# A change to a kernel

A Trainium2 kernel in raw Bass for eight cores. Each change is traced through the code before it is run; then its result is given, and at the end why.

## The inputs

From the reference program:

~~~python
kernel_name = 'mk_seq_postln_d1_jaxref_1024_44a54b'
def setup_inputs(seed: int = 0):
    np.random.seed(seed)
    _w = jnp.asarray
    def _L0_attn_setup():
        import jax, jax.numpy as jnp
        import numpy as np
        import math
        B, T, D = (4, 2048, 1024)
        H = 16
        HD = D // H
        LAT = 128
        ROPE = 32
        EPS = 1e-06
        def rms_norm(x, g):
            rms = jnp.sqrt(jnp.mean(x * x, axis=-1, keepdims=True) + EPS)
            return g * (x / rms)
        key = jax.random.key(seed)
        ks = jax.random.split(key, 7)
        s = lambda fan_in: 1.0 / math.sqrt(fan_in)
        x = jax.random.normal(ks[0], (B, T, D), dtype=jnp.float32)
        Wq = jax.random.normal(ks[1], (D, D), dtype=jnp.float32) * s(D)
        Wkv = jax.random.normal(ks[2], (D, LAT), dtype=jnp.float32) * s(D)
        Wk = jax.random.normal(ks[3], (LAT, H * ROPE), dtype=jnp.float32) * s(LAT)
        Wv = jax.random.normal(ks[4], (LAT, H * (HD - ROPE)), dtype=jnp.float32) * s(LAT)
        Wo = jax.random.normal(ks[5], (D, D), dtype=jnp.float32) * s(D)
        q_g = jnp.ones((HD,), dtype=jnp.float32)
        k_g = jnp.ones((ROPE,), dtype=jnp.float32)
        return {'x': x, 'Wq': Wq, 'Wkv': Wkv, 'Wk': Wk, 'Wv': Wv, 'Wo': Wo, 'q_g': q_g, 'k_g': k_g}
    _L0_attn_in = _L0_attn_setup()
    def _L0_ffn_setup():
        import jax, jax.numpy as jnp
        import numpy as np
        HIDDEN = 1024
        INNER = 4096
        def _weight_quant(w):
            scale = 1.0 / jnp.clip(jnp.mean(jnp.abs(w)), 1e-05)
            wq = jnp.clip(jnp.round(w * scale), -1.0, 1.0) / scale
            return w + jax.lax.stop_gradient(wq - w)
        def _act_quant(x):
            scale = 127.0 / jnp.clip(jnp.max(jnp.abs(x), axis=-1, keepdims=True), 1e-05)
            xq = jnp.clip(jnp.round(x * scale), -128.0, 127.0) / scale
            return x + jax.lax.stop_gradient(xq - x)
        def _bitlinear(x, w):
            return jnp.einsum('bsi,oi->bso', _act_quant(x), _weight_quant(w))
        key = jax.random.key(seed)
        k0, k1, k2, k3 = jax.random.split(key, 4)
        x = jax.random.normal(k0, (4, 2048, HIDDEN), dtype=jnp.float32)
        w_gate = jax.random.normal(k1, (INNER, HIDDEN), dtype=jnp.float32) / np.sqrt(HIDDEN)
        w_up = jax.random.normal(k2, (INNER, HIDDEN), dtype=jnp.float32) / np.sqrt(HIDDEN)
        w_down = jax.random.normal(k3, (HIDDEN, INNER), dtype=jnp.float32) / np.sqrt(INNER)
        return {'x': x, 'w_gate': w_gate, 'w_up': w_up, 'w_down': w_down}
    _L0_ffn_in = _L0_ffn_setup()
    _d = {
        "L0_attn_x": _L0_attn_in["x"],
        "L0_attn_Wq": _L0_attn_in["Wq"],
        "L0_attn_Wkv": _L0_attn_in["Wkv"],
        "L0_attn_Wk": _L0_attn_in["Wk"],
        "L0_attn_Wv": _L0_attn_in["Wv"],
        "L0_attn_Wo": _L0_attn_in["Wo"],
        "L0_attn_q_g": _L0_attn_in["q_g"],
        "L0_attn_k_g": _L0_attn_in["k_g"],
        "L0_ffn_w_gate": _L0_ffn_in["w_gate"],
        "L0_ffn_w_up": _L0_ffn_in["w_up"],
        "L0_ffn_w_down": _L0_ffn_in["w_down"],
    }
    _x0 = _d["L0_attn_x"]
    _d["L0_attn_x"] = jax.random.normal(jax.random.fold_in(jax.random.key(seed), 1), (4, 4096, 1024), dtype=_x0.dtype)
    del _x0
    return _d
~~~

## The kernel

This version passes the check below. Parts that the changes do not touch are left out, as marked.

~~~python
import numpy as np
import concourse.bass as bass
import concourse.mybir as mybir
from contextlib import ExitStack
from concourse.bass_utils import run_bass_kernel_spmd
F32 = mybir.dt.float32
BF16 = mybir.dt.bfloat16
FP8 = mybir.dt.float8e4
I8 = mybir.dt.int8
AF = mybir.ActivationFunctionType
ALU = mybir.AluOpType
AX = mybir.AxisListType.X
MAGIC = float(np.float32(1.5 * 2 ** 23))
T = 4096
D = 1024
OWN = 2048
INNER = 4096
class Ctr:
    __slots__ = ("h", "v")
    def __init__(self, h):
        self.h = h
        self.v = 0
class Prog:
    ENGS = ("tensor", "vector", "scalar", "gpsimd", "sync")
    def __init__(self):
        self.q = {e: [] for e in self.ENGS}
        self.past = {e: {} for e in self.ENGS}
    def op(self, eng, fn, after=(), inc=None, n=1):
# ... lines 29 to 45 left out
        def runner(ops):
            def run(e):
                for fn, waits, inc in ops:
                    for h, v in waits:
                        e.wait_ge(h, v)
                    if fn is None:
                        continue
                    inst = fn(e)
                    if inc is not None:
                        inst.then_inc(inc[0], inc[1])
            return run
# ... lines 57 to 60 left out
class Ring:
    def __init__(self, bufs):
        self.bufs = list(bufs)
        self.free = [None] * len(self.bufs)
        self.held = [False] * len(self.bufs)
        self.i = 0
    def add(self, buf, tok):
        self.bufs.append(buf)
        self.free.append(tok)
        self.held.append(False)
    def take(self):
        for _ in self.bufs:
            k = self.i % len(self.bufs)
            self.i += 1
            if not self.held[k]:
                self.held[k] = True
                return k
        raise RuntimeError("no buffer is free")
    def give(self, k, tok):
        self.held[k] = False
        self.free[k] = tok
def build_nc():
    nc = bass.Bass("TRN2", target_bir_lowering=False)
    dx = nc.dram_tensor("xt", [8, 128, 4096], F32, kind="ExternalInput").ap()
    dxo = nc.dram_tensor("xo", [OWN, D], F32, kind="ExternalInput").ap()
    dwq = nc.dram_tensor("wq", [128, 8192], F32, kind="ExternalInput").ap()
    dwkv = nc.dram_tensor("wkv", [128, 1024], F32, kind="ExternalInput").ap()
    dwk = nc.dram_tensor("wk", [128, 512], F32, kind="ExternalInput").ap()
    dwv = nc.dram_tensor("wv", [128, 512], F32, kind="ExternalInput").ap()
    dwo = nc.dram_tensor("woef", [128, 4096], F32, kind="ExternalInput").ap()
    dwf = nc.dram_tensor("wffn", [24, 128, 4096], F32, kind="ExternalInput").ap()
    dgc = nc.dram_tensor("gcol", [128, 2], F32, kind="ExternalInput").ap()
    dgr = nc.dram_tensor("grow", [128, 64], F32, kind="ExternalInput").ap()
    dhf = nc.dram_tensor("hflag", [128, 1], F32, kind="ExternalInput").ap()
    dy = nc.dram_tensor("y", [OWN, D], F32, kind="ExternalOutput").ap()
    sW = nc.dram_tensor("scr_w", [24, 128, 1024], F32, kind="Internal").ap()
    sx1 = nc.dram_tensor("scr_x1", [OWN, D], F32, kind="Internal").ap()
    sxq = nc.dram_tensor("scr_xq", [OWN, D], BF16, kind="Internal").ap()
    P = Prog()
    es = ExitStack()
    with es:
        sem = lambda n: Ctr(es.enter_context(nc.semaphore(n)))
        cT, cA, cV, cG = sem("cT"), sem("cA"), sem("cV"), sem("cG")
        def pe(fn, after=(), sig=False):
            return P.op("tensor", fn, after, cT if sig else None)
        def act(fn, after=()):
            return P.op("scalar", fn, after, cA)
        def dve(fn, after=()):
            return P.op("vector", fn, after, cV)
        def pool(fn, after=()):
            return P.op("gpsimd", fn, after, cG)
        def dma(eng, out, in_, s, after=()):
            return P.op(eng, lambda e: e.dma_start(out=out, in_=in_), after, s, 16)
        def xpose(out, in_, s, after=()):
            return P.op("sync", lambda e: e.dma_start_transpose(out=out, in_=in_), after, s, 16)
        sb = lambda name, shape, dt: es.enter_context(nc.sbuf_tensor(name, shape, dt))
        psb = lambda name, shape, dt: es.enter_context(nc.psum_tensor(name, shape, dt))
# ... lines 118 to 121 left out
        epsc = sb("epsc", [128, 1], F32)
        gcol = sb("gcol_sb", [128, 2], F32)
        hflag = sb("hflag_sb", [128, 1], F32)
        gq = sb("gq", [128, 1], F32)
# ... lines 126 to 144 left out
        R = sb("R", [128, 17408], F32)
        S = sb("S", [128, 8192], F32)
        rv = lambda a, n: R[:, a:a + n]
        h0 = [rv(0, 4096), rv(4096, 4096)]
        hE = rv(8192, 2048).bitcast(BF16)
        NW = 4
        wbuf4 = [rv(10240 + 1024 * k, 1024) for k in range(NW)]
        wbuf = [w.bitcast(FP8) for w in wbuf4]
        hm = [rv(14336 + 512 * k, 512) for k in range(2)]
        hq = [rv(15360 + 512 * k, 512).bitcast(BF16) for k in range(2)]
        tg = [rv(16384 + 512 * k, 512) for k in range(2)]
        NF, KEEP = 7, 3
        fw = [rv(2048 * k, 2048) for k in range(NF)] + [rv(14336, 2048)]
        qb = sb("qb", [128, 2048], F32)
        fq4 = [qb[:, 512 * k:512 * k + 512] for k in range(3)]
        fq = [q.bitcast(FP8) for q in fq4]
        fi = qb[:, 1536:2048].bitcast(I8)
        junk = rv(14336, 1024).bitcast(BF16)
        kvT = [rv(15360 + 256 * k, 256).bitcast(BF16) for k in range(2)]
        wkv = rv(15872, 512).bitcast(BF16)
        wk = rv(16384, 256).bitcast(BF16)
        wv = rv(16640, 256).bitcast(BF16)
        onesf = rv(16896, 128)
        grow = rv(17024, 64)
        wq = S[:, 0:4096].bitcast(BF16)
        xt = [S[:, 4096:6144].bitcast(BF16), S[:, 6144:8192].bitcast(BF16)]
        xqT = [S[:, 1024 * k:1024 * k + 1024].bitcast(BF16) for k in range(2)]
        woef = S[:, 2048:4096].bitcast(BF16)
        r_t = [S[:, 4096:5120], sb("r_t1", [128, D], F32)[:]]
        n_t = S[:, 5120:6144]
# ... lines 175 to 180 left out
        ab = lambda name, shape, dt: att.enter_context(nc.sbuf_tensor(name, shape, dt))
        khat = ab("khat", [128, 4 * T], BF16)
        vtok = ab("vtok", [128, 32 * 512], BF16)
        qn = ab("qn", [128, 4 * OWN], BF16)
        NPT = 3
        PT = [ab(f"PT{k}", [128, 2048], BF16) for k in range(NPT)]
        sq = [PT[0][:, 512 * k:512 * k + 512] for k in range(4)]
        lnb = [PT[1][:, 1024 * k:1024 * k + 1024].bitcast(F32) for k in range(2)]
        rsb = [PT[2][:, 1024 * k:1024 * k + 1024].bitcast(F32) for k in range(2)]
        qS, qW, qWo = sem("qS"), sem("qW"), sem("qWo")
        dma("sync", gcol[:], dgc, qS)
        dma("sync", grow, dgr, qS)
        t_small = dma("sync", hflag[:], dhf, qS)
        dma("gpsimd", wkv, dwkv, qW)
        dma("gpsimd", wk, dwk, qW)
        t_w = dma("gpsimd", wv, dwv, qW)
        pool(lambda e: e.memset(mhalf[:], -0.5))
        t_eps = pool(lambda e: e.memset(epsc[:], 1e-6))
# ... lines 199 to 215 left out
        t = dve(lambda e: e.tensor_reduce(negM[:], grow[:, 0:32], AX, ALU.max,
                                          apply_absolute_value=True), [t])
        t_gq = dve(lambda e: e.tensor_scalar_mul(
            negM[:], negM[:], -1.01 * 0.125 * 8.0 * float(np.sqrt(32.0))), [t])
        qF = [sem(f"qF{k}") for k in range(NF + 1)]
        qFo = [sem(f"qFo{k}") for k in range(3)]
        wring = Ring([w[:] for w in ps_w])
        def f0_items(wi):
            return ([("sum", wi, j) for j in range(16)]
                    + [("keep", wi, j) for j in range(16 - KEEP, 16)]
                    + [("quant", wi, j) for j in range(16 - KEEP)])
        fill = [it for wi in range(3) for it in f0_items(wi)]
        order = [("x", 0, 0), ("x", 0, 1)] + [("wq", q, 0) for q in range(4)]
        for c5 in range(8):
            n = (7, 3)[c5 % 2]
            order += fill[:n]
            fill = fill[n:]
        order += fill
        loads = [it for it in order if it[0] != "keep"]
        n_main = order.index(("quant", 2, 0))
        n_mainl = loads.index(("quant", 2, 0))
        n_sums = order.index(("sum", 2, 15))
        def src_of(it):
            kind, a, b = it
            if kind == "x":
                return dx[a][:, b * 2048:b * 2048 + 2048]
            if kind == "wq":
                return dwq[:, a * 2048:a * 2048 + 2048]
            return dwf[8 * a + b // 2][:, (b % 2) * 2048:(b % 2) * 2048 + 2048]
        t_x, t_wq = [None] * 8, None
        xt_free = [None, None]
        t_wready = [[] for _ in range(3)]
        slots, slots2 = list(range(NF)), [NF]
        slot_of, t_ld, s_free = {}, {}, [None] * (NF + 1)
        t_fq = [None] * 3
        st = {"proj": False, "load": 0, "item": 0, "q": 0, "scl": None, "sum": [], "junk": None, "fi": None}
        def stream_prefetch():
            while st["load"] < len(loads):
                main = st["load"] < n_mainl
                free = slots if main else slots2
                if not free or not (main or st["proj"] and st["item"] > n_sums):
                    return
                k = free.pop(0)
                it = loads[st["load"]]
                t_ld[it] = dma("sync", fw[k], src_of(it), qF[k],
                               [s_free[k]] + ([] if main else t_proj + [st["junk"]]))
                slot_of[it] = k
                st["load"] += 1
        def stream_step():
            nonlocal t_wq
            if st["item"] >= len(order):
                return
            it = order[st["item"]]
            st["item"] += 1
# ... lines 270 to 278 left out
            elif kind == "wq":
                ww = wq[:, a * 2048:a * 2048 + 2048]
                t = t_wq = dve(lambda e, k=k, ww=ww: e.tensor_copy(ww, fw[k]), [t_ld[key]])
            elif kind == "sum":
                n = 16 * a + b
                if b % 3 == 0:
                    t = dve(lambda e, k=k, n=n: e.tensor_reduce(
                        wabs[:, n:n + 1], fw[k], AX, ALU.add, apply_absolute_value=True),
                        [t_ld[key]])
                else:
                    t = st["junk"] = act(lambda e, k=k, n=n: e.activation(
                        junk, fw[k], AF.Abs, accum_out=wabs[:, n:n + 1]),
# ... lines 291 to 306 left out
            else:
                o = st["q"] % 3
                st["q"] += 1
                t = dve(lambda e, k=k, a=a: e.tensor_scalar(
                    fi, fw[k], wscl[:, a:a + 1], -1.0, ALU.mult, ALU.max),
                    [t_ld[key], st["scl"], st["fi"]])
                t2 = st["fi"] = dve(lambda e, o=o: e.tensor_scalar(
                    fq[o], fi, 1.0, None, ALU.min, saturate=False), [t, t_fq[o]])
            if kind != "sum" or b < 16 - KEEP:
                s_free[k] = t
                if k < NF and st["load"] < n_mainl:
                    slots.append(k)
                elif k in (4, NF):
                    slots2.append(k)
            stream_prefetch()
            if kind in ("keep", "quant"):
                t_fq[o] = dma("sync", sW[8 * a + b // 2, :, (b % 2) * 512:(b % 2) * 512 + 512],
                              fq4[o], qFo[o], [t2])
                t_wready[a].append(t_fq[o])
        def stream_until(kind, a):
            while any(it[:2] == (kind, a) for it in order[st["item"]:]):
                stream_step()
        banks = Ring(sc4 + [ps_den[:], ps_pv[:]])
        def bank():
            k = banks.take()
            return k, banks.bufs[k]
        sq_free, n_sq = [None] * 4, [0]
        rs_free, n_rs = [None] * 2, [0]
        def squares(parts):
            res = []
            for (tt, pp) in parts:
                i = n_sq[0] % 4
                n_sq[0] += 1
                res.append((i, act(lambda e, i=i, pp=pp: e.activation(
                    sq[i], pp, AF.Square), [tt, sq_free[i]])))
            return res
        def inv_rms(t_sq, inv):
            b2, p2 = bank()
            for n, (i, tt) in enumerate(t_sq):
                t2 = pe(lambda e, i=i, n=n, p2=p2: e.matmul(
                    p2, bd32[:], sq[i], start=(n == 0), stop=(n == len(t_sq) - 1)),
                    [tt, banks.free[b2], t_const], n == len(t_sq) - 1)
            for i, tt in t_sq:
                sq_free[i] = t2
            k = n_rs[0] % 2
            n_rs[0] += 1
            t3 = act(lambda e, k=k, p2=p2: e.activation(
                lnb[k], p2, AF.Ln, bias=epsc[:, 0:1], scale=inv), [t2, t_eps])
            banks.give(b2, t3)
            t4 = act(lambda e, k=k: e.activation(rsb[k], lnb[k], AF.Exp, scale=-0.5),
                     [t3, rs_free[k]])
            return k, t4
        t_kv, t_last = [None] * 8, [None] * 8
        qXc = [sem("qXc0"), sem("qXc1")]
        def load_x(c5):
            t_x[c5] = dma("gpsimd", xt[c5 % 2], dx[c5], qXc[c5 % 2], [xt_free[c5 % 2]])
        def latent(c5):
            if c5 == 0:
                stream_until("x", 0)
            x, kb = xt[c5 % 2], kvT[c5 % 2]
            b, pb = bank()
            for c in range(8):
                t = pe(lambda e, c=c, x=x, pb=pb: e.matmul(
                    pb, wkv[:, c * 128:(c + 1) * 128], x[:, c * 512:(c + 1) * 512],
                    start=(c == 0), stop=(c == 7)),
                    [t_x[c5], t_w, banks.free[b]] if c == 0 else [], c == 7)
            t_kv[c5] = dve(lambda e, kb=kb, pb=pb: e.tensor_copy(kb, pb),
                           [t, t_last[c5 - 2] if c5 > 1 else None])
            banks.give(b, t_kv[c5])
            xt_free[c5 % 2] = t
        def queries(c5, gi):
            x = xt[c5 % 2]
            qs = []
            for half in range(2):
                b1, p1 = bank()
                cc = (2 * gi + half) * 128
                for c in range(8):
                    t1 = pe(lambda e, c=c, cc=cc, p1=p1: e.matmul(
                        p1, wq[:, c * D + cc:c * D + cc + 128],
                        x[:, c * 512:(c + 1) * 512], start=(c == 0), stop=(c == 7)),
                        [t_wq, t_x[c5], banks.free[b1]] if c == 0 else [], c == 7)
                qs.append((b1, p1, t1))
            xt_free[c5 % 2] = t1
            t_sq = squares([(q[2], q[1]) for q in qs])
            yield
            banks.give(qs[1][0], t_sq[1][1])
            k, t4 = inv_rms(t_sq, 1.0 / 64.0)
            yield
            co = (c5 // 2) * 2048 + gi * 512
            p1 = qs[0][1]
            rs_free[k] = ends["q"] = dve(lambda e: e.scalar_tensor_tensor(
                qn[:, co:co + 512], p1, gq[:, 0:1], rsb[k], ALU.mult, ALU.mult), [t4, t_gq])
            banks.give(qs[0][0], ends["q"])
        def keys_values(c5, hc):
            kb = kvT[c5 % 2]
            b1, p1 = bank()
            t1 = pe(lambda e: e.matmul(
                p1, wk[:, hc * 128:(hc + 1) * 128], kb, start=True, stop=True),
                [t_kv[c5], banks.free[b1]], True)
            t_sq = squares([(t1, p1)])
            b3, p3 = bank()
            t3 = t_last[c5] = pe(lambda e: e.matmul(
                p3, kb[:, hc * 128:(hc + 1) * 128], wv, start=True, stop=True),
                [banks.free[b3]], True)
            yield
            k, t4 = inv_rms(t_sq, 1.0 / 32.0)
            yield
            o = (4 * c5 + hc) * 512
            ends["v"] = act(lambda e: e.copy(vtok[:, o:o + 512], p3), [t3])
            banks.give(b3, ends["v"])
            co = hc * T + c5 * 512
            rs_free[k] = ends["k"] = dve(lambda e: e.tensor_mul(
                khat[:, co:co + 512], p1, rsb[k]), [t4])
            banks.give(b1, ends["k"])
        ends = {}
        old = None
        load_x(1)
        latent(0)
        stream_until("wq", 3)
        for c5 in range(8):
            jobs = [queries(c5, gi) for gi in range(4)] if c5 % 2 == 0 else []
            jobs += [keys_values(c5, hc) for hc in range(4)]
            for n, job in enumerate(jobs):
                next(job)
                if old:
                    next(old)
                if n % 5 != 4:
                    stream_step()
                if old:
                    next(old, None)
                old = job
                if n == len(jobs) - 2 and c5 < 7:
                    latent(c5 + 1)
                if c5 < 6 and n == (4 if c5 % 2 == 0 else 0):
                    if c5 % 2 == 0:
                        load_x(c5 + 2)
                    elif c5 > 0:
                        load_x(c5 + 2)
        next(old)
        next(old, None)
        t_khat, t_v, t_q = ends["k"], ends["v"], ends["q"]
        t_proj = [t_khat, t_v, t_q, (cT, cT.v), (cA, cA.v)]
        st["proj"] = True
        t_wo = dma("gpsimd", woef, dwo, qWo, t_proj)
        PSr = ps_sc.rearrange("p (j n) -> p j n", j=4)
        PTr = [p.rearrange("p (j n) -> p j n", j=4) for p in PT]
        pt_free = [list(t_proj) for _ in range(NPT)]
        sc_free = [list(t_proj) for _ in range(2)]
        den_free = pv_free = t_proj
        qXo, qX1s, qXqs = [sem("qXo0"), sem("qXo1")], sem("qX1s"), sem("qXqs")
        t_xo = [None] * 16
        t_x1s = [None] * 16
        t_xqs = [None] * 16
        t_outc = [None] * 4
        r_free = [list(t_proj), []]
        wo_pend = []
        ln_stores = []
        def layernorm_stats(src, p):
            tt = []
            for hh in range(2):
                tt.append(dve(lambda e, hh=hh: e.bn_stats(
                    st6[:, 12 * p + 6 * hh:12 * p + 6 * hh + 6], src[hh][0]), [src[hh][1]]))
            t1 = dve(lambda e: e.bn_aggr(mv[:, 4 * p:4 * p + 2], st6[:, 12 * p:12 * p + 12]), tt)
            t2 = pool(lambda e: e.tensor_scalar(mv[:, 4 * p + 3:4 * p + 4],
                                                mv[:, 4 * p + 1:4 * p + 2], 1e-5, None,
                                                ALU.add), [t1])
            return pool(lambda e: e.tensor_tensor(mv[:, 4 * p + 2:4 * p + 3],
                                                  mv[:, 4 * p + 3:4 * p + 4], mhalf[:],
                                                  ALU.pow), [t2])
        def load_xo(ti):
            t_xo[ti] = dma("sync", r_t[ti % 2], dxo[ti * 128:ti * 128 + 128, :], qXo[ti % 2],
                           r_free[ti % 2])
        def wo_ln1(ti):
# ... lines 480 to 496 left out
            def norm1():
                t_rs = layernorm_stats([state[0], state[1]], 0)
                state["n"] = dve(lambda e: e.tensor_scalar(
                    rt, rt, mv[:, 0:1], mv[:, 2:3], ALU.subtract, ALU.mult), [t_rs])
            def quant():
                t = dve(lambda e: e.tensor_reduce(sm[:, 0:1], rt, AX, ALU.max,
                                                  apply_absolute_value=True), [state["n"]])
                t = dve(lambda e: e.tensor_scalar_max(xsA[:, ti:ti + 1], sm[:, 0:1], 1e-5), [t])
                t = dve(lambda e: e.reciprocal(sm[:, 1:2], xsA[:, ti:ti + 1]), [t])
                t = dve(lambda e: e.tensor_scalar_mul(sm[:, 2:3], sm[:, 1:2], 127.0), [t])
                t1 = dve(lambda e: e.tensor_scalar(n_t, rt, sm[:, 2:3], MAGIC,
                                                   ALU.mult, ALU.add), [t])
                t2 = dve(lambda e: e.tensor_scalar(xq_t, n_t, MAGIC, 127.0,
                                                   ALU.subtract, ALU.min),
                         [t1, t_xqs[ti - 1] if ti else None])
                state["q"] = t2
            def store():
                t_x1s[ti] = dma("sync", sx1[ti * 128:ti * 128 + 128, :], rt, qX1s, [state["n"]])
                t_xqs[ti] = dma("sync", sxq[ti * 128:ti * 128 + 128, :], xq_t, qXqs,
                                [state["q"]])
                r_free[ti % 2] = [t_x1s[ti]]
                if ti + 2 < 16:
                    load_xo(ti + 2)
                ln_done[0] = ti + 1
            return [lambda: project(0), lambda: project(1), norm1, quant, None, store]
        def wo_step(n):
            while wo_pend and n:
                n -= 1
                w = wo_pend.pop(0)
                if w:
                    w()
                if not wo_pend:
                    t_outc_free[0] = (cT, cT.v)
        def chain(gi, t_mm):
            nonlocal den_free, pv_free
            if gi == 0 and wo_pend:
# ... lines 533 to 543 left out
        t_outc_free = [None]
        def den_mms(sc, stc, smax, pp, dep):
            for j in range(4):
                pe(lambda e, j=j: e.matmul(
                    ps_den[32 * j:32 * j + 32, stc:512], ones32[:],
                    PT[pp][:, j * 512 + stc:j * 512 + 512], start=(sc == 0),
                    stop=(sc == smax - 1), skip_group_check=True, tile_position=(0, 32 * j)),
                    dep + (den_free if sc == 0 else []) if j == 0 else [])
        def pv_mms(gi, sc, stc, smax, pp):
            j0 = sc // 2
            vt = (2 * (j0 // 4) + sc % 2) * 4 + j0 % 4
# ... lines 555 to 566 left out
        LAG = 2
# ... lines 568 to 571 left out
        def attention():
            pend = []
            n_step = 0
            for tc in range(4):
                for gi in range(4):
                    smax = 8 * tc + 8
                    for sc in range(smax):
                        j0 = sc // 2
                        stc = 128 * (j0 - 4 * tc) if sc >= 8 * tc else 0
                        pp = n_step % NPT
                        kc = gi * T + (j0 // 4) * 1024 + (sc % 2) * 512 + (j0 % 4) * 128
                        old = pend.pop(0) if len(pend) == LAG else None
                        t_sc = []
                        for j in range(4):
                            t = pe(lambda e, j=j, gi=gi, tc=tc, kc=kc, stc=stc: e.matmul(
                                ps_sc[:, j * 512 + stc:j * 512 + 512],
                                khat[32 * j:32 * j + 32, kc:kc + 128],
                                qn[32 * j:32 * j + 32, tc * 2048 + gi * 512 + stc:
                                   tc * 2048 + gi * 512 + 512],
                                start=True, stop=True, tile_position=(32 * j, 0)),
                                sc_free[j // 2] if j % 2 == 0 else [], j % 2 == 1)
                            if j % 2 == 1:
                                t_sc.append(t)
                                if j == 1 and old and not ffn_on[0]:
                                    den_mms(*old[0])
                        for hf in range(2):
                            t = act(lambda e, hf=hf, pp=pp, stc=stc: e.activation(
# ... lines 599 to 657 left out
        def flush():
            while post:
                post.pop(0)()
        def load_w(upto):
            while nwl[0] < min(upto, len(wlist)):
                n = nwl[0]
                k = n % NW
                while wlist[n] >= 16 and st["item"] < len(order):
                    stream_step()
                t_wl[n] = dma("sync", wbuf4[k], sW[wlist[n]], qWf[k],
                              w_free[k] + t_wready[wlist[n] // 8])
                nwl[0] += 1
        class HSet:
            def __init__(self, h, e, sems):
                self.h = h
                self.hqT = [e, h[0][:, 0:2048].bitcast(BF16)]
                self.x1 = [h[1][:, 2048 + 1024 * i:3072 + 1024 * i] for i in range(2)]
                self.free = [[], []]
                self.x1_free = [[], []]
                self.e_free = []
# ... lines 678 to 694 left out
        def try_prologue(u):
            if u < 8 and t_in[u] is None and ln_done[0] >= 2 * u + 2:
                prologue(u)
            return u < 8 and t_in[u] is not None
# ... lines 699 to 732 left out
                            def silu(k=k, b=b, tt=tt):
                                tg_free[k] = dve(
                                    lambda e: e.scalar_tensor_tensor(
                                        tg[k], tg[k], 1.0, wring.bufs[b], ALU.add, ALU.mult),
                                    [tt])
                                wring.give(b, tg_free[k])
# ... lines 739 to 742 left out
                    def rest(k=k, bu=bu, tu=tu, i=i, io=io):
                        hh = hs.h[i][:, io * 512:io * 512 + 512]
                        x1f = hs.x1_free[io // 2 - 2] if i == 1 and io >= 4 else []
                        t3 = dve(lambda e: e.tensor_mul(hh, tg[k], wring.bufs[bu]),
                                 [tg_free[k], tu] + hs.free[i] + x1f)
                        tg_free[k] = t3
                        wring.give(bu, t3)
                        p = 16 * (u % 2)
                        t_am.append(dve(lambda e: e.tensor_reduce(
                            am[:, p + 8 * i + io:p + 8 * i + io + 1], hh, AX, ALU.max,
                            apply_absolute_value=True), [t3]))
# ... lines 754 to 767 left out
            def scales():
                t = dve(lambda e: e.tensor_reduce(
                    f(0), am[:, p:p + 16].rearrange("p (i n) -> p i n", i=2), AX, ALU.max), t_am)
                t = dve(lambda e: e.tensor_mul(f(1), f(0), xsC[:, sl]), [t])
                t = dve(lambda e: e.tensor_scalar_max(f(1), f(1), 1e-5), [t])
                t1 = dve(lambda e: e.reciprocal(f(2), f(1)), [t])
                out["r"] = dve(lambda e: e.scalar_tensor_tensor(
                    f(3), f(2), 127.0, xsC[:, sl], ALU.mult, ALU.mult), [t1])
                out["s"] = dve(lambda e: e.tensor_scalar(
                    f(4), f(1), swb[:, 2:3], 1.0 / 127.0, ALU.mult, ALU.mult), [t1])
# ... lines 778 to 798 left out
        def x1_load(u, hs):
            ts = []
            for i in range(2):
                ti = 2 * u + i
                ts.append(dma("sync", hs.x1[i], sx1[ti * 128:ti * 128 + 128, :], qX1[i],
                              hs.free[1] + [t_x1s[ti]]))
            return ts
# ... lines 806 to 838 left out
                                    def evict(b=b, i=i, fh=fh, t=t):
                                        hf = hs.x1[i][:, fh * 512:fh * 512 + 512]
                                        t2 = dve(lambda e: e.scalar_tensor_tensor(
                                            hf, wring.bufs[b],
                                            fs[:, 16 * (u % 2) + 8 + i:16 * (u % 2) + 9 + i], hf,
                                            ALU.mult, ALU.add), [t, t_x1[i], out["s"]])
                                        wring.give(b, t2)
                                        t_r2[i][fh] = t2
# ... lines 847 to 860 left out
                def store():
                    ty = dma("sync", dy[ti * 128:ti * 128 + 128, :], hs.x1[i], qY[i], [t])
                    hs.x1_free[i] = [ty]
                    t_y.append(ty)
# ... lines 865 to 869 left out
        def put_stores():
            while later:
                later.pop(0)()
# ... lines 873 to 875 left out
        def ffn():
            u = 0
            t_f0.extend([(cV, cV.v), (cG, cG.v), (cA, cA.v)])
            for k in range(NW):
                w_free[k] = list(t_f0)
            setA.free = [list(t_f0), list(t_f0)]
            tg_free[:] = [(cV, cV.v)] * 2
            t = dve(lambda e: e.scalar_tensor_tensor(swgu[:], swb[:, 0:1], 0.5, swb[:, 1:2],
                                                     ALU.mult, ALU.mult), t_f0)
            t_f0.append(t)
            while u < 8 and not att_over[0]:
                while not try_prologue(u):
                    yield None
                load_w(NW)
                t_am = yield from up(u, setA)
                if u == 0:
                    setA.e_free = [(cV, cV.v)]
                    hm_free[:] = hq_free[:] = [(cV, cV.v)] * 2
                parts, out = quant_parts(u, setA, t_am)
                for p in parts[:2]:
                    p()
                yield -16
                yield from down(u, setA, out, parts[2:])
                u += 1
            if u == 8:
                return
            hB = [sb("hB0", [128, 4096], F32), sb("hB1", [128, 4096], F32)]
            setB = HSet([hB[0][:], hB[1][:]], sb("hBE", [128, 4096], BF16)[:], None)
            setB.free = [list(t_att_end), list(t_att_end)]
            setB.e_free = list(t_att_end)
            wlist[nw[0]:] = w_up + (w_up + w_down) * (7 - u) + w_down
            sets = [setB, setA]
            last = None
            for v in range(u, 8):
                hs = sets[(v - u) % 2]
                while not try_prologue(v):
                    yield None
                between = []
                if last is not None:
                    between, out = quant_parts(last[0], last[1], last[2])
                t_am = yield from up(v, hs, between)
                if last is not None:
                    yield from down(last[0], last[1], out)
                last = (v, hs, t_am)
            parts, out = quant_parts(last[0], last[1], last[2])
            for p in parts[:2]:
                p()
            yield from down(last[0], last[1], out, parts[2:])
            put_stores()
        ffn_on = [False]
        ffn_it = [None]
        RATE = 7.0
        credit = items = 0.0
        for part in attention():
            items += 0.2 if ffn_on[0] else 0.65
            while items >= 1.0:
                items -= 1.0
                stream_step()
            if st["item"] >= n_main and ffn_it[0] is None:
                ffn_it[0] = ffn()
                ffn_on[0] = True
            if ffn_it[0] is not None:
                credit += RATE / 2.0 * part
                while credit > 0:
# ... lines 940 to 946 left out
        for _ in ffn_it[0]:
# ... lines 948 to 952 left out
_NC_CACHE = None
def _get_nc():
    global _NC_CACHE
    if _NC_CACHE is None:
        _NC_CACHE = build_nc()
    return _NC_CACHE
def kernel(L0_attn_x, L0_attn_Wq, L0_attn_Wkv, L0_attn_Wk, L0_attn_Wv, L0_attn_Wo,
           L0_attn_q_g, L0_attn_k_g, L0_ffn_w_gate, L0_ffn_w_up, L0_ffn_w_down):
    x = np.asarray(L0_attn_x, dtype=np.float32)
    wq = np.asarray(L0_attn_Wq, dtype=np.float32)
    wq = np.ascontiguousarray(
        wq.reshape(D, 4, 4, 2, 32).transpose(0, 1, 3, 2, 4).reshape(D, D))
    fold = lambda a: np.ascontiguousarray(
        a.reshape(-1, 128, a.shape[1]).transpose(1, 0, 2).reshape(128, -1))
    wq = fold(wq)
    wkv = fold(np.asarray(L0_attn_Wkv, dtype=np.float32))
    wk = np.ascontiguousarray(np.asarray(L0_attn_Wk, dtype=np.float32))
    wv = np.ascontiguousarray(np.asarray(L0_attn_Wv, dtype=np.float32))
    wo = np.asarray(L0_attn_Wo, dtype=np.float32)
    woef = fold(wo.reshape(16, 64, D)[:, :32, :].reshape(512, D))
    qg = np.asarray(L0_attn_q_g, dtype=np.float32)[:32]
    kg = np.asarray(L0_attn_k_g, dtype=np.float32)
    gcol = np.ascontiguousarray(np.stack([np.tile(qg, 4), np.tile(kg, 4)], axis=1))
    grow = np.ascontiguousarray(np.tile(np.concatenate([qg, kg])[None, :], (128, 1)))
# ... lines 977 to 983 left out
    for core in range(8):
# ... lines 985 to 989 left out
        xt = np.stack([fold(xp[c].T) for c in range(8)])
# ... lines 991 to 998 left out
    for core in range(8):
# ... lines 1000 to 1003 left out
~~~

## The check

Each version is built for the chip and then run in the instruction-level simulator with its race detector on. The run must end, and the outputs must be finite and agree with the reference within bounds. A version can fail by a data race, a semaphore race, a deadlock, NaN or inf, wrong values, a read of memory that it has not written, or a refusal by the build. The simulator fills memory that was never written with NaN and refuses most reads of bytes that still belong to an earlier tile.

## Change 1, to the kernel above

~~~diff
--- before.py
+++ after.py
@@ -153,7 +153,7 @@
         hm = [rv(14336 + 512 * k, 512) for k in range(2)]
         hq = [rv(15360 + 512 * k, 512).bitcast(BF16) for k in range(2)]
         tg = [rv(16384 + 512 * k, 512) for k in range(2)]
-        NF, KEEP = 7, 3
+        NF, KEEP = 7, (3, 0, 3)
         fw = [rv(2048 * k, 2048) for k in range(NF)] + [rv(14336, 2048)]
         qb = sb("qb", [128, 2048], F32)
         fq4 = [qb[:, 512 * k:512 * k + 512] for k in range(3)]
@@ -166,8 +166,8 @@
         wv = rv(16640, 256).bitcast(BF16)
         onesf = rv(16896, 128)
         grow = rv(17024, 64)
-        wq = S[:, 0:4096].bitcast(BF16)
-        xt = [S[:, 4096:6144].bitcast(BF16), S[:, 6144:8192].bitcast(BF16)]
+        wq = rv(6144, 4096).bitcast(BF16)
+        xt = [rv(10240 + 2048 * k, 2048).bitcast(BF16) for k in range(2)]
         xqT = [S[:, 1024 * k:1024 * k + 1024].bitcast(BF16) for k in range(2)]
         woef = S[:, 2048:4096].bitcast(BF16)
         r_t = [S[:, 4096:5120], sb("r_t1", [128, D], F32)[:]]
@@ -184,9 +184,12 @@
         qn = ab("qn", [128, 4 * OWN], BF16)
         NPT = 3
         PT = [ab(f"PT{k}", [128, 2048], BF16) for k in range(NPT)]
-        sq = [PT[0][:, 512 * k:512 * k + 512] for k in range(4)]
-        lnb = [PT[1][:, 1024 * k:1024 * k + 1024].bitcast(F32) for k in range(2)]
-        rsb = [PT[2][:, 1024 * k:1024 * k + 1024].bitcast(F32) for k in range(2)]
+        sq = [S[:, 256 * k:256 * k + 256].bitcast(BF16) for k in range(4)]
+        rsb = [S[:, 1024 + 512 * k:1536 + 512 * k] for k in range(2)]
+        fw += [vtok[:, 8192:12288].bitcast(F32), vtok[:, 12288:16384].bitcast(F32),
+               khat[:, 8192:12288].bitcast(F32), khat[:, 12288:16384].bitcast(F32),
+               qn[:, 4096:8192].bitcast(F32)]
+        lent = {4: (8, 10, 12), 6: (9, 11)}
         qS, qW, qWo = sem("qS"), sem("qW"), sem("qWo")
         dma("sync", gcol[:], dgc, qS)
         dma("sync", grow, dgr, qS)
@@ -217,19 +220,15 @@
                                           apply_absolute_value=True), [t])
         t_gq = dve(lambda e: e.tensor_scalar_mul(
             negM[:], negM[:], -1.01 * 0.125 * 8.0 * float(np.sqrt(32.0))), [t])
-        qF = [sem(f"qF{k}") for k in range(NF + 1)]
+        qF = [sem(f"qF{k}") for k in range(len(fw))]
         qFo = [sem(f"qFo{k}") for k in range(3)]
         wring = Ring([w[:] for w in ps_w])
         def f0_items(wi):
             return ([("sum", wi, j) for j in range(16)]
-                    + [("keep", wi, j) for j in range(16 - KEEP, 16)]
-                    + [("quant", wi, j) for j in range(16 - KEEP)])
+                    + [("keep", wi, j) for j in range(16 - KEEP[wi], 16)]
+                    + [("quant", wi, j) for j in range(16 - KEEP[wi])])
         fill = [it for wi in range(3) for it in f0_items(wi)]
         order = [("x", 0, 0), ("x", 0, 1)] + [("wq", q, 0) for q in range(4)]
-        for c5 in range(8):
-            n = (7, 3)[c5 % 2]
-            order += fill[:n]
-            fill = fill[n:]
         order += fill
         loads = [it for it in order if it[0] != "keep"]
         n_main = order.index(("quant", 2, 0))
@@ -245,8 +244,9 @@
         t_x, t_wq = [None] * 8, None
         xt_free = [None, None]
         t_wready = [[] for _ in range(3)]
-        slots, slots2 = list(range(NF)), [NF]
-        slot_of, t_ld, s_free = {}, {}, [None] * (NF + 1)
+        slots, slots2 = [0, 1, 2, 8, 9, 10, 11, 12], [NF]
+        in_use, busy = set(slots), set()
+        slot_of, t_ld, s_free = {}, {}, [[] for _ in fw]
         t_fq = [None] * 3
         st = {"proj": False, "load": 0, "item": 0, "q": 0, "scl": None, "sum": [], "junk": None, "fi": None}
         def stream_prefetch():
@@ -258,8 +258,9 @@
                 k = free.pop(0)
                 it = loads[st["load"]]
                 t_ld[it] = dma("sync", fw[k], src_of(it), qF[k],
-                               [s_free[k]] + ([] if main else t_proj + [st["junk"]]))
+                               s_free[k] + ([] if main else t_proj + [st["junk"]]))
                 slot_of[it] = k
+                busy.add(k)
                 st["load"] += 1
         def stream_step():
             nonlocal t_wq
@@ -281,7 +282,7 @@
                 t = t_wq = dve(lambda e, k=k, ww=ww: e.tensor_copy(ww, fw[k]), [t_ld[key]])
             elif kind == "sum":
                 n = 16 * a + b
-                if b % 3 == 0:
+                if b % 2 == 0:
                     t = dve(lambda e, k=k, n=n: e.tensor_reduce(
                         wabs[:, n:n + 1], fw[k], AX, ALU.add, apply_absolute_value=True),
                         [t_ld[key]])
@@ -312,9 +313,10 @@
                     [t_ld[key], st["scl"], st["fi"]])
                 t2 = st["fi"] = dve(lambda e, o=o: e.tensor_scalar(
                     fq[o], fi, 1.0, None, ALU.min, saturate=False), [t, t_fq[o]])
-            if kind != "sum" or b < 16 - KEEP:
-                s_free[k] = t
-                if k < NF and st["load"] < n_mainl:
+            if kind != "sum" or b < 16 - KEEP[a]:
+                s_free[k] = [t]
+                busy.discard(k)
+                if k in in_use and st["load"] < n_mainl:
                     slots.append(k)
                 elif k in (4, NF):
                     slots2.append(k)
@@ -326,6 +328,16 @@
         def stream_until(kind, a):
             while any(it[:2] == (kind, a) for it in order[st["item"]:]):
                 stream_step()
+        def end_loan(c5):
+            for k in lent.get(c5, ()):
+                in_use.discard(k)
+                if k in slots:
+                    slots.remove(k)
+        def take_back(c5):
+            end_loan(c5)
+            while any(k in busy for k in lent.get(c5, ())):
+                stream_step()
+            return [t for k in lent.get(c5, ()) for t in s_free[k]]
         banks = Ring(sc4 + [ps_den[:], ps_pv[:]])
         def bank():
             k = banks.take()
@@ -340,8 +352,9 @@
                 res.append((i, act(lambda e, i=i, pp=pp: e.activation(
                     sq[i], pp, AF.Square), [tt, sq_free[i]])))
             return res
-        def inv_rms(t_sq, inv):
-            b2, p2 = bank()
+        def inv_rms(t_sq, inv, banks):
+            b2 = banks.take()
+            p2 = banks.bufs[b2]
             for n, (i, tt) in enumerate(t_sq):
                 t2 = pe(lambda e, i=i, n=n, p2=p2: e.matmul(
                     p2, bd32[:], sq[i], start=(n == 0), stop=(n == len(t_sq) - 1)),
@@ -351,10 +364,9 @@
             k = n_rs[0] % 2
             n_rs[0] += 1
             t3 = act(lambda e, k=k, p2=p2: e.activation(
-                lnb[k], p2, AF.Ln, bias=epsc[:, 0:1], scale=inv), [t2, t_eps])
+                rsb[k], p2, AF.Ln, bias=epsc[:, 0:1], scale=inv), [t2, t_eps, rs_free[k]])
             banks.give(b2, t3)
-            t4 = act(lambda e, k=k: e.activation(rsb[k], lnb[k], AF.Exp, scale=-0.5),
-                     [t3, rs_free[k]])
+            t4 = act(lambda e, k=k: e.activation(rsb[k], rsb[k], AF.Exp, scale=-0.5), [t3])
             return k, t4
         t_kv, t_last = [None] * 8, [None] * 8
         qXc = [sem("qXc0"), sem("qXc1")]
@@ -390,7 +402,7 @@
             t_sq = squares([(q[2], q[1]) for q in qs])
             yield
             banks.give(qs[1][0], t_sq[1][1])
-            k, t4 = inv_rms(t_sq, 1.0 / 64.0)
+            k, t4 = inv_rms(t_sq, 1.0 / 64.0, banks)
             yield
             co = (c5 // 2) * 2048 + gi * 512
             p1 = qs[0][1]
@@ -409,56 +421,164 @@
                 p3, kb[:, hc * 128:(hc + 1) * 128], wv, start=True, stop=True),
                 [banks.free[b3]], True)
             yield
-            k, t4 = inv_rms(t_sq, 1.0 / 32.0)
+            k, t4 = inv_rms(t_sq, 1.0 / 32.0, banks)
             yield
             o = (4 * c5 + hc) * 512
             ends["v"] = act(lambda e: e.copy(vtok[:, o:o + 512], p3), [t3])
             banks.give(b3, ends["v"])
-            co = hc * T + c5 * 512
+            co = (4 * c5 + hc) * 512
             rs_free[k] = ends["k"] = dve(lambda e: e.tensor_mul(
                 khat[:, co:co + 512], p1, rsb[k]), [t4])
             banks.give(b1, ends["k"])
+        def latent2(c5):
+            x, kb = xt[c5 % 2], kvT[c5 % 2]
+            b = wring.take()
+            pb = wring.bufs[b]
+            for c in range(8):
+                t = pe(lambda e, c=c: e.matmul(
+                    pb, wkv[:, c * 128:(c + 1) * 128], x[:, c * 512:(c + 1) * 512],
+                    start=(c == 0), stop=(c == 7)),
+                    [t_x[c5], wring.free[b]] if c == 0 else [], c == 7)
+                if c == 3:
+                    yield
+            t_kv[c5] = dve(lambda e: e.tensor_copy(kb, pb), [t, t_last[c5 - 2]])
+            wring.give(b, t_kv[c5])
+            xt_free[c5 % 2] = t
+        def queries2(c5, gi):
+            x = xt[c5 % 2]
+            t_sq = []
+            for half in (1, 0):
+                b1 = wring.take()
+                p1 = wring.bufs[b1]
+                cc = (2 * gi + half) * 128
+                for c in range(8):
+                    t1 = pe(lambda e, c=c, cc=cc, p1=p1: e.matmul(
+                        p1, wq[:, c * D + cc:c * D + cc + 128],
+                        x[:, c * 512:(c + 1) * 512], start=(c == 0), stop=(c == 7)),
+                        [t_x[c5], wring.free[b1]] if c == 0 else [], c == 7)
+                t_sq += squares([(t1, p1)])
+                if half:
+                    wring.give(b1, t_sq[0][1])
+                yield
+            xt_free[c5 % 2] = t1
+            k, t4 = inv_rms(t_sq, 1.0 / 64.0, wring)
+            yield
+            co = (c5 // 2) * 2048 + gi * 512
+            rs_free[k] = ends["q"] = dve(lambda e: e.scalar_tensor_tensor(
+                qn[:, co:co + 512], p1, gq[:, 0:1], rsb[k], ALU.mult, ALU.mult), [t4] + t_back)
+            wring.give(b1, ends["q"])
+        def keys_values2(c5, hc):
+            kb = kvT[c5 % 2]
+            b3 = wring.take()
+            p3 = wring.bufs[b3]
+            t3 = pe(lambda e: e.matmul(
+                p3, kb[:, hc * 128:(hc + 1) * 128], wv, start=True, stop=True),
+                [t_kv[c5], wring.free[b3]], True)
+            o = (4 * c5 + hc) * 512
+            ends["v"] = dve(lambda e: e.tensor_copy(vtok[:, o:o + 512], p3), [t3] + t_back)
+            wring.give(b3, ends["v"])
+            b1 = wring.take()
+            p1 = wring.bufs[b1]
+            t1 = t_last[c5] = pe(lambda e: e.matmul(
+                p1, wk[:, hc * 128:(hc + 1) * 128], kb, start=True, stop=True),
+                [wring.free[b1]], True)
+            t_sq = squares([(t1, p1)])
+            yield
+            k, t4 = inv_rms(t_sq, 1.0 / 32.0, wring)
+            yield
+            rs_free[k] = ends["k"] = dve(lambda e: e.tensor_mul(
+                khat[:, o:o + 512], p1, rsb[k]), [t4] + t_back)
+            wring.give(b1, ends["k"])
         ends = {}
+        t_back = []
+        t_tile = [None] * 4
         old = None
         load_x(1)
         latent(0)
-        stream_until("wq", 3)
-        for c5 in range(8):
-            jobs = [queries(c5, gi) for gi in range(4)] if c5 % 2 == 0 else []
-            jobs += [keys_values(c5, hc) for hc in range(4)]
-            for n, job in enumerate(jobs):
-                next(job)
-                if old:
-                    next(old)
-                if n % 5 != 4:
-                    stream_step()
-                if old:
-                    next(old, None)
-                old = job
-                if n == len(jobs) - 2 and c5 < 7:
-                    latent(c5 + 1)
-                if c5 < 6 and n == (4 if c5 % 2 == 0 else 0):
-                    if c5 % 2 == 0:
-                        load_x(c5 + 2)
-                    elif c5 > 0:
-                        load_x(c5 + 2)
+        jobs = [keys_values(0, hc) for hc in range(4)] + [queries(0, gi) for gi in range(4)]
+        jobs += [keys_values(1, hc) for hc in range(4)]
+        for n, job in enumerate(jobs):
+            if n == 4:
+                stream_until("wq", 3)
+            next(job)
+            if old:
+                next(old)
+            if n >= 4:
+                stream_step()
+            if old:
+                next(old, None)
+            old = job
+            if n == 6:
+                latent(1)
+            elif n == 8:
+                load_x(2)
+            elif n == 9:
+                load_x(3)
         next(old)
         next(old, None)
-        t_khat, t_v, t_q = ends["k"], ends["v"], ends["q"]
-        t_proj = [t_khat, t_v, t_q, (cT, cT.v), (cA, cA.v)]
-        st["proj"] = True
-        t_wo = dma("gpsimd", woef, dwo, qWo, t_proj)
+        t_tile[0] = [ends["k"], ends["v"], ends["q"]]
+        t_p1 = [(cV, cV.v), (cT, cT.v), (cA, cA.v)]
+        t_proj = []
+        def projections():
+            jobs = []
+            for c5 in range(2, 8):
+                jb = [queries2(c5, gi) for gi in range(4)] if c5 % 2 == 0 else []
+                jb += [keys_values2(c5, hc) for hc in range(4)]
+                if c5 == 2:
+                    jobs.append((2, latent2(2)))
+                for j in jb[:-1]:
+                    jobs.append((c5, j))
+                if c5 < 7:
+                    jobs.append((c5, latent2(c5 + 1)))
+                jobs.append((c5, jb[-1]))
+            n_of = {}
+            old, last_c5 = None, 2
+            for c5, job in jobs:
+                if c5 != last_c5:
+                    if old is not None:
+                        next(old, None)
+                        old = None
+                    if c5 % 2 == 0:
+                        t_tile[c5 // 2 - 1] = [ends["k"], ends["v"], ends["q"]]
+                    t_back.extend(take_back(c5))
+                    last_c5 = c5
+                n_of[c5] = n_of.get(c5, 0) + 1
+                if n_of[c5] == 3:
+                    end_loan(c5 + 1)
+                if n_of[c5] == (7 if c5 % 2 == 0 else 2) and c5 + 2 < 8:
+                    load_x(c5 + 2)
+                stages = 3 if job.__name__ == "queries2" else 2
+                if job.__name__ == "latent2":
+                    stages = 1
+                for _ in range(stages):
+                    next(job)
+                    if old is not None:
+                        next(old, None)
+                        old = None
+                    yield
+                old = job
+            next(old, None)
+            t_tile[3] = [ends["k"], ends["v"], ends["q"]]
+            t_proj.extend([ends["k"], ends["v"], ends["q"], (cT, cT.v), (cA, cA.v)])
+            st["proj"] = True
+            for k in range(3, NF):
+                s_free[k] = list(t_proj)
+                in_use.add(k)
+                if st["load"] < n_mainl:
+                    slots.append(k)
+        proj_it = projections()
+        t_wo = dma("gpsimd", woef, dwo, qWo)
         PSr = ps_sc.rearrange("p (j n) -> p j n", j=4)
         PTr = [p.rearrange("p (j n) -> p j n", j=4) for p in PT]
-        pt_free = [list(t_proj) for _ in range(NPT)]
-        sc_free = [list(t_proj) for _ in range(2)]
-        den_free = pv_free = t_proj
+        pt_free = [[] for _ in range(NPT)]
+        sc_free = [list(t_p1) for _ in range(2)]
+        den_free = pv_free = t_p1
         qXo, qX1s, qXqs = [sem("qXo0"), sem("qXo1")], sem("qX1s"), sem("qXqs")
         t_xo = [None] * 16
         t_x1s = [None] * 16
         t_xqs = [None] * 16
         t_outc = [None] * 4
-        r_free = [list(t_proj), []]
+        r_free = [[], []]
         wo_pend = []
         ln_stores = []
         def layernorm_stats(src, p):
@@ -573,13 +693,15 @@
             pend = []
             n_step = 0
             for tc in range(4):
+                while t_tile[tc] is None:
+                    next(proj_it, None)
                 for gi in range(4):
                     smax = 8 * tc + 8
                     for sc in range(smax):
                         j0 = sc // 2
                         stc = 128 * (j0 - 4 * tc) if sc >= 8 * tc else 0
                         pp = n_step % NPT
-                        kc = gi * T + (j0 // 4) * 1024 + (sc % 2) * 512 + (j0 % 4) * 128
+                        kc = ((2 * (j0 // 4) + sc % 2) * 4 + gi) * 512 + (j0 % 4) * 128
                         old = pend.pop(0) if len(pend) == LAG else None
                         t_sc = []
                         for j in range(4):
@@ -589,7 +711,8 @@
                                 qn[32 * j:32 * j + 32, tc * 2048 + gi * 512 + stc:
                                    tc * 2048 + gi * 512 + 512],
                                 start=True, stop=True, tile_position=(32 * j, 0)),
-                                sc_free[j // 2] if j % 2 == 0 else [], j % 2 == 1)
+                                (sc_free[j // 2] if j % 2 == 0 else [])
+                                + (t_tile[tc] if sc == gi == j == 0 else []), j % 2 == 1)
                             if j % 2 == 1:
                                 t_sc.append(t)
                                 if j == 1 and old and not ffn_on[0]:
@@ -927,11 +1050,13 @@
         RATE = 7.0
         credit = items = 0.0
         for part in attention():
-            items += 0.2 if ffn_on[0] else 0.65
+            if not st["proj"]:
+                next(proj_it, None)
+            items += 0.2 if ffn_on[0] else 0.65 if st["proj"] else 0.55
             while items >= 1.0:
                 items -= 1.0
                 stream_step()
-            if st["item"] >= n_main and ffn_it[0] is None:
+            if st["item"] >= n_main and st["proj"] and ffn_it[0] is None:
                 ffn_it[0] = ffn()
                 ffn_on[0] = True
             if ffn_it[0] is not None:
~~~

### Trace

1. Hunks in order.
- KEEP becomes (3, 0, 3).
- `wq` moves to R 6144..10240 and `xt` to R 10240..14336.
- `sq` moves to S 0..1024 and `rsb` to S 1024..2048; `lnb` goes.
- `fw` gains slots 8..12 inside `vtok`, `khat`, `qn`, and `qF` grows from 8 to 13 semaphores.
- Stream order loses its `for c5 in range(8)` loop. `slots` starts at 0, 1, 2, 8..12; `s_free` holds lists; `busy`, `in_use`, `end_loan`, `take_back` are new.
- Sums alternate on b % 2.
- `inv_rms` takes a ring and runs Exp in place.
- `khat` is laid out by (4*c5+hc)*512.
- `latent2`, `queries2`, `keys_values2` use `wring`. `projections()` covers c5 2..7 during attention.
- Start tokens change to `t_p1`, [] and `t_tile`; `kc` changes; FFN waits for `st["proj"]`.

2. Aliases in R. `fw[3]`,`fw[4]` cover 6144..10240, exactly `wq`; `fw[5]`,`fw[6]` cover `xt`. Slots 3..6 are absent from `slots` until `projections` ends, when `s_free[k] = list(t_proj)`. `junk` (14336..15360) and `fw[7]` lie past `xt`. `fw[7]` covers `kvT` and `wkv`, and its loads need `st["proj"]` and wait on `t_proj`.

3. Loans. `fw[8]` is `vtok` 8192..12288, written by c5=4 (8192..10240) and c5=5. `fw[9]` is c5=6,7. `khat` now has the same layout, so 10 and 11 match. `fw[12]` is `qn` 4096..8192, first written at c5=4. `lent` recalls 8, 10, 12 at 4 and 9, 11 at 6. `take_back` steps until none is busy and returns `s_free`, which every later write waits on through `+ t_back`. For c5=2,3 the writes stop at 8192 (`qn` at 4096), below every loan.

4. Is `kc` consistent with the write? For j0=5, sc=11, gi=2: (2*1+1)*4+2 = 14, times 512, plus 128. The write for c5=3, hc=2 is at 14*512. They agree. With j0=0, sc=0, gi=3: 1536, the c5=0, hc=3 block.

5. Can the stream starve? With loans ended, slots 0, 1, 2 remain. Sums 13, 14, 15 of wi=2 hold all three, but the next item is keep 13, which needs no load. Items are consumed in load order, so the earliest missing item always gets a freed slot.

6. Does the stream reach `quant 2` before `proj`, when its load is refused? n_main = 6+32+32+19 = 89. The first phase does six items plus one for each n in 4..11: 14. `projections` has 36 (queries) + 48 (keys) + 6 (latent) = 90 yields, at 0.55 about 50 items, fewer where `t_tile` forces steps. Recalls force at most the loaded lookahead, 8 and about 5. That is near 77, under 89.

7. `xt` reuse. `load_x(2)` at n=8 follows queries(0,3), job 7, whose first stage set `xt_free[0]`. `load_x(3)` at n=9 follows latent(1) at n=6. For c5=2 the seventh job is kv1, after q3 (fifth) has set `xt_free[0]`; for c5=4 it is kv2. For c5=3,5 the second job follows the complete latent2 of that chunk. `latent2(4)` comes after `load_x(4)`. `kvT` is rewritten behind `t_last[c5 - 2]`.

8. Does `wring` run out? The ring size is not printed; two is taken, since `sc4`, `ps_den` and `ps_pv` account for six of the eight banks. At a yield a job holds at most one. The next job's first stage takes the other, then `next(old, None)` gives the first back. `keys_values2` gives b3 before taking b1, so `take` skips the held bank and finds the same one, with `wring.free` carrying the copy. `queries2` gives half 1 before yielding; `inv_rms` then takes the second. Stage counts 3, 2, 1 equal the yields. A hidden `project`, `chain` or scale step that takes one bank and returns it fits; those bodies are left out.

9. PSUM order from first phase to attention. `sc_free`, `den_free`, `pv_free` are `t_p1`, holding the cV, cT and cA counts after the last first-phase job. This covers all six shared banks. PT aliases nothing now, so an empty `pt_free` is enough.

10. Removed waits. `queries2` has no `t_wq`, but queries(0, gi) on PE waited for it. `t_gq` was waited on the same DVE queue. The Trainium skill's VectorE page warns that a same-engine read-after-write needs a semaphore; a wait already passed on that queue serves later instructions. In-place Exp waits t3, and Ln waits `rs_free[k]`, whose last DVE reader is emitted before the ring returns to k: each job finishes before the next `inv_rms`.

11. Tile readiness. The first score matmul of each tc waits `t_tile[tc]`, set once the last job is finished. Tokens of k, v, q are the newest, and both score and PV matmuls follow on PE. At c5=4, tile 1 gets ends after kv(3,3); tile 3 after the last job. `vt` has (2*(j0//4)+sc%2)*4 + j0%4, matching unchanged `vtok`.

12. S region. `xqT` covers `sq` and `rsb`. Its loads are in hidden prologue code, but FFN starts only with `proj` set, and the prefetch after the sums puts a `t_proj` wait on the sync queue before any transpose issued there. `woef`, at 2048..4096, and `r_t[0]`, at 4096, meet neither `sq` nor `rsb`, so loading without a wait is ordered.

13. `junk` question: sum 15 of wi=2 now runs on ACT, where 15 % 3 gave DVE. Could `fw[7]` be loaded before that write? The printed `stream_prefetch()` follows the assignment to `st["junk"]`, so its wait includes it. An earlier hidden call cannot be judged.

14. FFN reuse. `wbuf` over `xt` and `h0` over `wq` wait `t_f0`, taken after `proj`. The last cV operation depends through ACT on the last PE reads. `tg` over `wk`,`wv` waits cV likewise. `qF` semaphores keep one load in flight each. New `bitcast` views are 4096 bf16 as 2048 F32, aligned.

15. Every wait names a token already emitted, so no cycle arises. No fault appears in the printed lines. The riskiest new access is the late `khat`/`vtok`/`qn` write over lent slots, closed by `take_back` and `t_back`. Residual risk is a hidden `wring` user and hidden stream lines. The forecast is a pass.

Verdict before the run: it passes the check (chance of passing: 80 in 100).

### Result

The version failed with a data race.

~~~text
RaceCondition: Single-core race (core 0)
WRITE(R) without proper synchronization with prior op WRITE(R) that updates qF7 to 16, but this WRITE only waited on qF7 >= 0. The prior op is SDMA packets on HWDGE queue of SP (qSPDynamicHW) engines 0,1,2,3,4,5,6,7,8,9,10,11,12,13,14,15 (#144 on engine 0).
Prior Instruction I-14712 :  SP DMACopy out=[dt.float32@R_set+14336:[[17408, 128], [1, 2048]]] in=[dt.float32@wffn_set+8388608:[[4096, 128], [1, 2048]]] queue=qSPDynamicHW mode=Copy oob_is_err=True cce_op=AluOpType.bypass single_packet=False ant_dge_precooked=True  update:S[qF7]+=16
Current Instruction I-12575 : ACT Activation out=[dt.bfloat16@R_set+28672:[[34816, 128], [1, 2048]], dt.float32@wabs_set+47:[[48, 128], [1, 1]]] in=[dt.float32@R_set+8192:[[17408, 128], [1, 2048]], 0, 1, 0] func=ActivationFunctionType.Abs  update:S[cA]++1
~~~

## Trying a fix

Step 13 asked this question but left it open. The prior write is the load of `("quant", 2, 0)` into `fw[7]` at R 14336. The current write is the ACT sum with n = 47, that is `("sum", 2, 15)`, into `junk` at the same place. `stream_step` raises `st["item"]` to `n_sums + 1` before this sum is emitted, so a prefetch inside that step, likely in the left-out lines 270 to 278, passes the guard with `st["junk"]` still naming sum 13. With `b % 3` sum 15 ran on DVE and sum 14 was the last writer of `junk`; `b % 2 == 0` made sum 15 the last one. The load must be held until its token is stored. Moving the guard one item later does this and keeps the new engine split.

~~~diff
--- before.py
+++ after.py
@@ -254,5 +254,5 @@
                 main = st["load"] < n_mainl
                 free = slots if main else slots2
-                if not free or not (main or st["proj"] and st["item"] > n_sums):
+                if not free or not (main or st["proj"] and st["item"] > n_sums + 1):
                     return
                 k = free.pop(0)
~~~

The first call that may load a quant item of matrix 2 now falls in the step of `("keep", 2, 13)`, after `st["junk"]` holds sum 15, so the sync queue waits for the last write of `junk`. Three keep steps precede `("quant", 2, 0)` and each ends in a prefetch, so nothing starves. No buffer or semaphore is added. The remaining risk is a second race in the overlapped projections or in left-out lines, which this early stop may have hidden. Chance of passing: 82 in 100.

The patched version passed the check.

The pass bears out that the race came from a load issued inside the step of sum 15, before its token was stored. The try put that call in the left-out lines 270 to 278 as likely. The patch cures the fault, though it was not run on a chip. It gives up one step of prefetch lead; the DVE and ACT split stays. Swapping the parity, so that odd sums run on DVE, is another place, untested.

## Why change 1 failed

A buffer shared by two writers on different engines needs a wait that covers the writer that is last, read when its token exists. The rule follows from the code: `dma` keeps the token that `st["junk"]` holds when it is called. Before the change the last `junk` writer was one item earlier, so its token was already stored at every point that could issue the load. The Trainium skill's architecture overview calls unsynchronised access by independent engines a real hazard: on a chip, `junk` landing after the load would corrupt weights that the quant step reads.

The trace in hindsight. Step 13 went wrong. It asked the right question, then closed it with "An earlier hidden call cannot be judged". It can be deduced. The only printed call stands at the end of `stream_step`, yet the first step, reached through `latent(0)` and `stream_until("x", 0)`, already needs a load in `t_ld`. Everything else between `def stream_prefetch()` and that first step, apart from the left-out lines 291 to 306 of the `sum` branch, which an `x` item does not run, is printed and makes no call, so one must run inside the step, between `st["item"] += 1` and the `elif kind == "wq"` branch. The lines do not show whether it runs on every step, but the trace had to assume that it may.

Step 15's "No fault appears in the printed lines" falls with it. Recounted, the 90 yields and the value 89 for `n_main` in step 6 hold, as do the slot ranges in steps 2 and 3. The patched version passed with both unchanged.

To carry over. When a change moves work to another engine that also writes a shared scratch buffer, check which item is now the last writer, and whether any issue point of the buffer's next user can run before that writer's token is stored. Deduce such calls from what the first trip needs.
